# A change to a kernel

A Trainium2 kernel in raw Bass. Each change is traced through the code before it is run; then its result is given, and at the end why.

## The inputs

From the reference program:

~~~python
kernel_name = 'mk_decoder_preln_d1_seqx_r8_4acd30'
~~~

The reference program's inputs, by name, type and shape:

~~~text
x: float32 [32, 56, 256]
ctx_2048: float32 [32, 1500, 256]
mask_BxS2_ik0: int32 [32, 1500]
L0_attn_gamma: float32 [256]
L0_attn_Wq: float32 [256, 2048]
L0_attn_Wkv: float32 [256, 256]
L0_attn_Wo: float32 [2048, 256]
L0_xattn_Wq: float32 [256, 256]
L0_xattn_bq: float32 [256]
L0_xattn_Wk: float32 [256, 256]
L0_xattn_bk: float32 [256]
L0_xattn_Wv: float32 [256, 256]
L0_xattn_bv: float32 [256]
L0_xattn_Wo: float32 [256, 256]
L0_xattn_bo: float32 [256]
L0_xattn_ln_gamma: float32 [256]
L0_xattn_ln_beta: float32 [256]
L0_xattn_residual_scale: float32 []
L0_ffn_gate_w: float32 [1024, 256]
L0_ffn_gate_b: float32 [1024]
L0_ffn_val_w: float32 [1024, 256]
L0_ffn_val_b: float32 [1024]
L0_ffn_out_w: float32 [256, 1024]
L0_ffn_out_b: float32 [256]
~~~

## The kernel

This version passes the check below. Parts that the changes do not touch are left out, as marked.

~~~python
from contextlib import ExitStack
import numpy as np
import concourse.bass as bass
from concourse import mybir
from concourse.alu_op_type import AluOpType as ALU
F32 = mybir.dt.float32
F32R = mybir.dt.float32r
BF16 = mybir.dt.bfloat16
I32 = mybir.dt.int32
ACT = mybir.ActivationFunctionType
X = mybir.AxisListType.X
P = 128
BATCH, S, D = 32, 56, 256
T_CTX = 1500
DC = D // P
ROWS = 2 * S
PAIRS = BATCH // 2
AH, DH = 16, 128
XH, HD = 16, 16
HG, HJ = 4, 4
HR, HE = 4, 2
HID = 4 * D
EPS = 1e-5
GROUP = 4
GROUPS = BATCH // GROUP
GP = GROUP // 2
GR = GROUP * S
AU = AH // 2
# ... lines 29 to 34 stand in the diff
BC = T_CTX // CHUNK
BT = T_CTX // TILE
PC = 2 * BC
PT = 2 * BT
QW = DC * HE * S
NT = PT // 2
BN = BT // 2
# ... lines 42 to 45 left out
LIMIT_LO, LIMIT_HI = float(np.exp(-50.0)), float(np.exp(50.0))
def wait_apart(eng, sem, value, open_sem):
    if not isinstance(value, int):
        value = eng.to_reg(value)
    eng.wait_ge(open_sem, 1)
    eng.wait_ge(sem, value)
class Chain:
    def __init__(self, eng, sem, base=0):
        self.eng, self.sem, self.base, self.n = eng, sem, base, 0
    def inc(self, ins):
        self.n += 1
        ins.then_inc(self.sem, 1)
    def value(self):
        return self.base + self.n
    def wait(self):
        self.eng.wait_ge(self.sem, self.value())
# ... lines 62 to 69 stand in the diff
            return ctx.enter_context(nc.sbuf_tensor(name, shape, dt))
        def sem(name):
            return ctx.enter_context(nc.semaphore(name))
        w_q = sb("w_q", [P, DC, AH * DH])
        w_kv = sb("w_kv", [P, DC, 2 * DH])
        w_o = sb("w_o", [P, AH, D])
        w_xq = sb("w_xq", [P, DC, D])
        b_xq = sb("b_xq", [P, DC])
        gamma = sb("gamma", [P, DC])
        cos = sb("cos", [P, S])
        sin = sb("sin", [P, S])
# ... lines 81 to 87 stand in the diff
        moments = sb("moments", [ROWS, PAIRS, 2])
        var_eps = sb("var_eps", [ROWS, PAIRS])
        rstd = sb("rstd", [ROWS, PAIRS])
# ... lines 91 to 94 left out
        minus_half = sb("minus_half", [ROWS, PAIRS])
        normed = [sb(f"normed{n}", [ROWS, GP, D]) for n in range(2)]
        normed2 = sb("normed2", [ROWS, D])
        xnT = [sb(f"xnT{n}", [P, DC, GROUP, SP]) for n in range(2)]
# ... lines 99 to 105 stand in the diff
        masked = sb("masked", [P, AU, 2, S])
        maxima = sb("maxima", [P, AU, 2])
# ... lines 108 to 119 stand in the diff
        wq_in = [sem(f"wq_in{n}") for n in range(4)]
# ... lines 121 to 126 left out
        raw_used = sem("raw_used")
        var_ready = sem("var_ready")
        rstd_ready = sem("rstd_ready")
# ... lines 130 to 139 left out
        rot_ready = sem("rot_ready")
# ... lines 141 to 151 left out
        SMALL = 5
# ... lines 153 to 159 stand in the diff
            units += more[0:1]
# ... lines 161 to 182 left out
        @block.sync
# ... lines 184 to 197 stand in the diff
            for n, (src, how, _) in enumerate(W):
                if n:
                    sp.wait_ge(raw_used, n)
# ... lines 201 to 206 stand in the diff
            for n in range(2):
                nc.gpsimd.memset(xnT[n][:, :, :, S:SP], 0.0).then_inc(pads_set, 1)
            for n in range(2):
# ... lines 210 to 244 stand in the diff
                    sines(("kv", g + 2))
            power(PAIRS - 1)
        @block.vector
        def _(dve):
            chain = Chain(dve, step_a)
            def norm_stats(first, last):
                for p in range(first, last):
                    chain.inc(nc.vector.bn_stats(stats[:, p, :], rows[:, p, :]))
                chain.wait()
                for p in range(first, last):
                    chain.inc(nc.vector.bn_aggr(moments[:, p, :], stats[:, p, :]))
                chain.wait()
# ... lines 257 to 263 stand in the diff
                                            ALU.subtract, ALU.mult).then_inc(normed_ready, 1)
            def rotary(name):
# ... lines 266 to 276 left out
                chain.wait()
                nc.vector.sem_inc(free(name), 1)
# ... lines 279 to 289 stand in the diff
                chain.inc(nc.vector.tensor_tensor(
# ... lines 291 to 293 left out
                chain.wait()
# ... lines 295 to 317 left out
            def quantise(n, part):
# ... lines 319 to 330 left out
                elif part == 2:
                    chain.wait()
                    chain(nc.vector.tensor_scalar(w_raw[:, :], w_raw[:, :], -ROUND, -1.0, ALU.add, ALU.max))
                    nc.vector.tensor_scalar(W[n][2][:, :, :].rearrange("p c n -> p (c n)"), w_raw[:, :], 1.0, None, ALU.min)\
                      .then_inc(raw_used, 1)
            dve.wait_ge(x_in[0], 16)
            norm_stats(0, GP)
            norm_rows(0)
# ... lines 339 to 348 stand in the diff
                g, j = divmod(p, GP)
                more = [("q", g + 1, AU // 2 * j + k) for k in range(AU // 2)] if g + 1 < GROUPS else []
# ... lines 351 to 354 left out
                for name in more[1:2]:
# ... lines 356 to 361 stand in the diff
                if p:
# ... lines 363 to 367 left out
                for name in more[3:4]:
# ... lines 369 to 374 stand in the diff
        def _(act):
            def normed_out(g):
                name = ("norm", g)
                act.wait_ge(unit_filled, UNIT[name] + 1)
                for c in range(DC):
                    nc.scalar.activation(xnT[g % 2][:, c, :, 0:S],
                                         bank(name)[:, c * GR:(c + 1) * GR].rearrange("p (b s) -> p b s", s=S),
                                         ACT.Copy, scale=gamma[:, c:c + 1]).then_inc(xnT_ready, 1)
                act.wait_ge(xnT_ready, DC * (g + 1))
                nc.scalar.sem_inc(free(name), 1)
# ... lines 385 to 400 left out
            def probs_out(p, k):
                act.wait_ge(probs_turned, 2 * p + k + 1)
                nc.scalar.copy(probsT[k][:, :, :, :],
# ... lines 404 to 410 stand in the diff
                name = ("norm2", p)
                act.wait_ge(unit_filled, UNIT[name] + 1)
                nc.scalar.copy(xn2T[:, :, :].rearrange("p c s -> p (c s)"), bank(name)[:, 0:DC * ROWS]).then_inc(xn2T_ready, 1)
# ... lines 414 to 423 left out
            act.wait_ge(small_in, 16 * SMALL)
            act.wait_ge(pads_set, 5)
# ... lines 426 to 433 stand in the diff
                g, j = divmod(p, GP)
                more = [("q", g + 1, AU // 2 * j + k) for k in range(AU // 2)] if g + 1 < GROUPS else []
                for name in more[0:1]:
                    swap(name)
# ... lines 438 to 443 stand in the diff
                    swap(name)
# ... lines 445 to 462 left out
        def _(pe):
# ... lines 464 to 468 left out
            def norm_turn(g):
                to = begin(("norm", g))
                pe.wait_ge(normed_ready, GP * (g + 1))
                for c in range(DC):
                    for k in range(GP):
                        at = c * GR + k * ROWS
                        ins = nc.tensor.transpose(to[:, at:at + ROWS], normed[g % 2][:, k, c * P:(c + 1) * P],
                                                  ident[0:ROWS, 0:ROWS])
                ins.then_inc(unit_filled, 1)
# ... lines 478 to 490 left out
            def heads_q(g, u):
                to = begin(("q", g, u))
                pe.wait_ge(xnT_ready, DC * (g + 1))
                for h in range(2):
                    for c in range(DC):
                        at = (2 * u + h) * DH
                        ins = nc.tensor.matmul(to[:, h * GR:(h + 1) * GR].rearrange("p (b s) -> p b s", s=S),
                                               w_q[:, c, at:at + DH], xnT[g % 2][:, c, :, 0:S],
                                               start=(c == 0), stop=(c == DC - 1))
                ins.then_inc(unit_filled, 1)
# ... lines 501 to 533 left out
            def out_rows(p):
                to = begin(("y", p))
# ... lines 536 to 542 stand in the diff
                to = begin(("norm2", p))
# ... lines 544 to 557 left out
            def total(n):
# ... lines 559 to 561 left out
                nc.tensor.matmul(to[:, 0:1], ones[:, :], w_sum[:, n:n + 1], start=True, stop=True).then_inc(unit_filled, 1)
            pe.wait_ge(small_in, 16 * SMALL)
            norm_turn(0)
            pe.wait_ge(wkv_in, 16)
# ... lines 566 to 575 stand in the diff
                more = [AU // 2 * j + k for k in range(AU // 2)] if g + 1 < GROUPS else []
# ... lines 577 to 583 left out
                for u in more[1:2]:
                    heads_q(g + 1, u)
                if p in TOTALS:
# ... lines 587 to 598 stand in the diff
                    norm2_turn(p - 1)
                if j and g + 2 < GROUPS:
                    keys_values(g + 2)
            cross_q(PAIRS - 2)
# ... lines 603 to 609 stand in the diff
        def sb(name, shape, dt=F32):
# ... lines 611 to 639 stand in the diff
        stats = sb("stats_b", [ROWS, 6])
        moments = sb("moments_b", [ROWS, 2])
        var_eps = sb("var_eps_b", [ROWS, 1])
        rstd = sb("rstd_b", [ROWS, 1])
        minus_half = sb("minus_half_b", [ROWS, 1])
        amax = sb("amax", [ROWS, 2])
        quant = sb("quant", [ROWS, 2])
# ... lines 647 to 672 stand in the diff
        keys_ready = sem("keys_ready")
        vals_ready = sem("vals_ready")
        spread_ready = sem("spread_ready")
        scores_ready = sem("scores_ready")
        exps_ready = sem("exps_ready")
# ... lines 678 to 680 left out
        tail_step = sem("tail_step")
# ... lines 682 to 684 left out
        side_read = sem("side_read")
        heads_ready = sem("heads_ready")
        var_ready = sem("var_ready_b")
        rstd_ready = sem("rstd_ready_b")
        xq_ready = sem("xq_ready_b")
        gate_ready = sem("gate_ready")
        sig_ready = sem("sig_ready")
# ... lines 692 to 733 stand in the diff
            def body(i, first, last):
# ... lines 735 to 741 stand in the diff
            body(0, True, False)
# ... lines 743 to 746 left out
            sp.wait_ge(out_stored, 16 * PAIRS)
# ... lines 748 to 763 stand in the diff
                for k in range(DC):
                    nc.gpsimd.tensor_tensor(
                        spread[r][:, k, :, :],
                        queries[:, k, n * S:(n + 1) * S].unsqueeze(1).to_broadcast([P, HE, S]),
                        head_of[:, :].unsqueeze(2).to_broadcast([P, HE, S]), ALU.mult).then_inc(spread_ready, 1)
# ... lines 769 to 771 left out
            def body(i, first, last):
                for c in range(PC):
# ... lines 774 to 776 left out
                    if c == 0 and not first:
                        pool.wait_ge(scores_ready, NT * i)
# ... lines 779 to 781 left out
                        power(2 * (i - 1) + 1)
# ... lines 783 to 792 stand in the diff
            body(LAST, False, True)
            power(2 * LAST)
            power(2 * LAST + 1)
# ... lines 796 to 802 stand in the diff
                nc.scalar.activation(keys[r][:, p, :], proj_ps[p][:, 0:CHUNK], ACT.Identity,
                                     bias=b_k[:, p:p + 1]).then_inc(keys_ready, 1)
            def exp_twin(i, t, warm):
                act.wait_ge(scores_ready, NT * i + t + 1)
                if warm:
                    act.wait_ge(probs_used, NT * i + t - 1)
# ... lines 809 to 815 left out
            def body(i, first, last):
                for t in range(NT):
# ... lines 818 to 820 left out
                    if half == 0:
                        for p in range(DC):
                            if not (last and c == PC - 1):
                                keys_out(x + 1, p, (c + 1) % 2)
                            if not (last and c >= PC - 2):
# ... lines 826 to 837 stand in the diff
            for i in range(1, LAST):
                body(i, False, False)
            body(LAST, False, True)
            for k in range(2):
# ... lines 842 to 858 stand in the diff
                                      proj_ps[q][0:TILE, :].rearrange("p (k h d) -> p k h d", k=2, d=HD))\
                  .then_inc(vals_ready, 1)
            def limit(i, t, half):
                dve.wait_ge(exps_ready, NT * i + t + 1)
# ... lines 863 to 869 left out
            def divide(p, k):
                dve.wait_ge(sums_read, 2 * p + k + 1)
                chain = Chain(dve, div_step, 6 * p + 3 * k)
                chain(nc.vector.reciprocal(inv[:, k, :, :], sums[:, k, :, :]))
                nc.vector.sem_inc(inv_ready, 1)
                chain(nc.vector.stream_shuffle(inv[:, k, :, :].rearrange("p a s -> p (a s)"),
                                               inv[:, k, :, :].rearrange("p a s -> p (a s)"), SWAP))
                chain(nc.vector.tensor_tensor(heads[:, :, k, :], sums[:, k, :, :], inv[:, k, :, :], ALU.mult))
                nc.vector.tensor_tensor(heads[:, :, k, :], heads[:, :, k, :],
                                        b_v[:, :].unsqueeze(2).to_broadcast([P, HG, S]), ALU.add)\
                  .then_inc(heads_ready, 1)
            def side(p, n):
                dve.wait_ge(side_ready, SIDES * p + n + 1)
            def tail_steps(p, first):
# ... lines 884 to 897 stand in the diff
                    chain(nc.vector.tensor_scalar(delta[:, :], delta[:, :], moments[:, 0:1], rstd[:, 0:1],
                                                  ALU.subtract, ALU.mult))
# ... lines 900 to 906 stand in the diff
                    chain(nc.vector.tensor_scalar(amax[:, k:k + 1], amax[:, k:k + 1], 1e-5, None, ALU.max))
# ... lines 908 to 919 left out
                def rows_turned():
                    side(p, 1)
                    nc.vector.tensor_copy(xqT[:, :, :].rearrange("p c n -> p (c n)"),
                                          side_ps[:, 0:ROWS].bitcast(BF16)).then_inc(side_read, 1)
# ... lines 924 to 930 stand in the diff
                    nc.vector.sem_inc(side_read, 1)
# ... lines 932 to 938 stand in the diff
# ... lines 939 to 962 left out
            def body(i, first, last):
                tail = {} if first else tail_steps(i - 1, False)
                for t in range(NT):
# ... lines 966 to 973 left out
                    if t == BN + 1:
# ... lines 975 to 980 stand in the diff
# ... lines 981 to 987 left out
            body(LAST, False, True)
# ... lines 989 to 1001 stand in the diff
# ... lines 1002 to 1019 left out
            def scores(i, t, warm):
# ... lines 1021 to 1028 stand in the diff
                    for k in range(DC):
                        for r in range(HR):
                            to = half * QW + k * HE * S
# ... lines 1032 to 1055 left out
            def side(p, n, ready, value):
                if n:
                    pe.wait_ge(side_read, SIDES * p + n)
                pe.wait_ge(ready, value)
            def tail_steps(p):
# ... lines 1061 to 1066 left out
                def turn_rows():
                    side(p, 1, xq_ready, p + 1)
                    for c in range(DC):
                        ins = nc.tensor.transpose(side_ps[:, c * ROWS // 2:(c + 1) * ROWS // 2].bitcast(BF16),
# ... lines 1071 to 1079 stand in the diff
                    side(p, 6, hq_ready, p + 1)
# ... lines 1081 to 1092 left out
            def body(i, first, last):
                tail = {} if first else tail_steps(i - 1)
                for t in range(NT):
# ... lines 1096 to 1104 left out
                    if t:
# ... lines 1106 to 1114 stand in the diff
            for i in range(1, LAST):
# ... lines 1116 to 1120 left out
def build(nc, dram, out):
    ctx = ExitStack()
    with ctx:
        def sb(name, shape, dt=F32):
# ... lines 1125 to 1132 stand in the diff
    cos, sin = np.cos(angle).astype(np.float32).T, np.sin(angle).astype(np.float32).T
# ... lines 1134 to 1166 left out
    dram = {name: nc.dram_tensor(f"in_{name}", v.shape, mybir.dt.from_np(v.dtype), kind="ExternalInput").ap()
            for name, v in arrays.items()}
# ... lines 1169 to 1172 left out
~~~

## The check

Each version is built for the chip and then run in the instruction-level simulator with its race detector on. The run must end, and the outputs must be finite and agree with the reference within bounds. A version can fail by a data race, a semaphore race, a deadlock, NaN or inf, wrong values, a read of memory that it has not written, or a refusal by the build. The simulator fills memory that was never written with NaN and refuses most reads of bytes that still belong to an earlier tile.

## Change 1, to the kernel above

~~~diff
--- before.py
+++ after.py
@@ -29,6 +29,7 @@
 SP = 64
 RING = 3
 TOTALS = (3, 7, 11)
+N_EARLY = 11 + 2 * HJ
 TILE = 125
 CHUNK = 500
 CT = CHUNK // TILE
@@ -62,8 +63,9 @@
     def __call__(self, ins):
         self.inc(ins)
         self.wait()
-def block_a(nc, dram, keep):
+def block_a(nc, dram, keep, early):
     rows, queries, gate_q, val_q, out_q, w_scale = keep
+    w_raw = early.raw
     ctx = ExitStack()
     with ctx:
         def sb(name, shape, dt=F32):
@@ -81,7 +83,6 @@
         causal = sb("causal", [P, S])
         ident = sb("ident_a", [P, P])
         ones = sb("ones_a", [P, P])
-        w_raw = sb("w_raw", [P, DC * HID])
         w_sum = sb("w_sum", [P, 3])
         w_inv = sb("w_inv", [P, 3])
         stats = sb("stats", [ROWS, PAIRS, 6])
@@ -99,7 +100,6 @@
         xn2T = sb("xn2T", [P, DC, ROWS])
         swapped = [sb(f"swapped{n}", [P, 2 * GR]) for n in range(4)]
         by_cos = [sb(f"by_cos{n}", [P, 2 * GR]) for n in range(2)]
-        by_sin = [sb(f"by_sin{n}", [P, 2 * GR]) for n in range(2)]
         keyT = [sb(f"keyT{n}", [P, GROUP, S]) for n in range(2)]
         values = [sb(f"values{n}", [P, GP, DH]) for n in range(2)]
         qT = [sb(f"qT{n}", [P, AU, GROUP, 2, SP]) for n in range(2)]
@@ -108,12 +108,18 @@
         probs = sb("probs", [P, AU, 2, SP])
         sums = sb("sums", [P, AU, 2])
         probsT = [sb(f"probsT{n}", [P, AU // 2, 2, S]) for n in range(2)]
-        outT = [sb(f"outT{n}", [P, AH, ROWS]) for n in range(2)]
+        outT = sb("outT", [P, AH, ROWS])
         unit_ps = [ctx.enter_context(nc.psum_tensor(f"unit_ps{n}", [P, 512], F32)) for n in range(RING)]
         score_ps = ctx.enter_context(nc.psum_tensor("a_score_ps", [P, 2, 512], F32))
         turn_ps = ctx.enter_context(nc.psum_tensor("turn_ps", [P, AU // 2, P], F32))
         out_ps = ctx.enter_context(nc.psum_tensor("out_ps", [P, 2, 512], F32))
         x_in = [sem(f"x_in{n}") for n in range(2)]
+        early_zero = sem("early_zero")
+        early_w_in = sem("early_w_in")
+        early_in = sem("early_in")
+        early_ctx_in = [sem(f"early_ctx_in{n}") for n in range(2)]
+        early_high = sem("early_high")
+        early_w_high = sem("early_w_high")
         small_in = sem("small_in")
         small2_in = sem("small2_in")
         wkv_in = sem("wkv_in")
@@ -153,7 +159,9 @@
         SMALL2 = 2
         W = [(dram["ffn_gate_wT"], "(c p) n -> p c n", gate_q), (dram["ffn_val_wT"], "(c p) n -> p c n", val_q),
              (dram["ffn_out_wT"], "(c p) n -> p c n", out_q)]
-        units = [("norm", 0), ("kv", 0)] + [("q", 0, u) for u in range(AU)] + [("norm", 1), ("kv", 1)]
+        half = AU // 2
+        units = [("norm", 0), ("kv", 0)] + [("q", 0, u) for u in range(half)] + [("norm", 1)]
+        units += [("q", 0, u) for u in range(half, AU)] + [("kv", 1)]
         for p in range(PAIRS):
             g, j = divmod(p, GP)
             more = [("q", g + 1, AU // 2 * j + k) for k in range(AU // 2)] if g + 1 < GROUPS else []
@@ -184,14 +192,15 @@
         def _(sp):
             x = dram["x"].rearrange("(n r) d -> r n d", r=ROWS)
             w = dram["attn_Wq"].rearrange("(c p) n -> p c n", p=P)
-            sp.dma_start(rows[:, 0:GP, :], x[:, 0:GP, :]).then_inc(x_in[0], 16)
-            for to, of in ((ident, dram["c_ident"]), (gamma, dram["attn_gamma"]), (cos, dram["c_cos"]), (sin, dram["c_sin"]),
-                           (causal, dram["c_causal"])):
+            sp.dma_start(rows[:, 0:2 * GP, :], x[:, 0:2 * GP, :]).then_inc(x_in[0], 16)
+            for to, of in ((ident, dram["c_ident"]), (gamma, dram["attn_gamma"])):
                 sp.dma_start(to[:, :], of).then_inc(small_in, 16)
             sp.dma_start(w_kv[:, :, :], dram["attn_Wkv"].rearrange("(c p) n -> p c n", p=P)).then_inc(wkv_in, 16)
+            for to, of in ((cos, dram["c_cos"]), (sin, dram["c_sin"]), (causal, dram["c_causal"])):
+                sp.dma_start(to[:, :], of).then_inc(small_in, 16)
             for n in range(4):
                 sp.dma_start(w_q[:, :, 512 * n:512 * n + 512], w[:, :, 512 * n:512 * n + 512]).then_inc(wq_in[n], 16)
-            sp.dma_start(rows[:, GP:PAIRS, :], x[:, GP:PAIRS, :]).then_inc(x_in[1], 16)
+            sp.dma_start(rows[:, 2 * GP:PAIRS, :], x[:, 2 * GP:PAIRS, :]).then_inc(x_in[1], 16)
             sp.dma_start(w_o[:, :, :], dram["attn_Wo"].rearrange("(h p) n -> p h n", p=P)).then_inc(wo_in, 16)
             sp.dma_start(w_xq[:, :, :], dram["xattn_WqT"].rearrange("(c p) n -> p c n", p=P)).then_inc(small2_in, 16)
             sp.dma_start(b_xq[:, :], dram["xattn_bq"]).then_inc(small2_in, 16)
@@ -201,6 +210,17 @@
                 c = src.shape[0] // P
                 sp.dma_start(w_raw[:, :].rearrange("p (c n) -> p c n", c=c), src.rearrange(how, p=P))\
                   .then_inc(raw_in[n], 16)
+                if n == 0:
+                    for k, name in enumerate(("xattn_WkT", "xattn_WvT")):
+                        sp.dma_start(early.w_f[:, k, :, :], dram[name].rearrange("(c p) n -> p c n", p=P))\
+                          .then_inc(early_w_in, 16)
+                    sp.wait_ge(early_zero, 2)
+                    for to, of in early.loads(dram):
+                        sp.dma_start(to, of).then_inc(early_in, 16)
+            sp.wait_ge(raw_used, 3)
+            for c in range(2):
+                sp.dma_start(early.ring(c), context_chunk(dram, c)).then_inc(early_ctx_in[c], 16)
+            sp.wait_ge(early_ctx_in[1], 16)
         @block.gpsimd
         def _(pool):
             nc.gpsimd.memset(minus_half[:, :], -0.5).then_inc(ones_set, 1)
@@ -210,35 +230,45 @@
                 nc.gpsimd.memset(qT[n][:, :, :, :, S:SP], 0.0).then_inc(pads_set, 1)
             nc.gpsimd.memset(probs[:, :, :, S:SP], 0.0).then_inc(pads_set, 1)
             nc.gpsimd.memset(ones[:, :], 1.0).then_inc(ones_set, 1)
+            nc.gpsimd.memset(early.b_v[:, :], 0.0).then_inc(early_zero, 1)
+            nc.gpsimd.memset(early.w_xo[:, :, :], 0.0).then_inc(early_zero, 1)
             pool.wait_ge(ones_set, 2)
             def sines(name):
                 r = ROT[name]
                 w = GR if name[0] == "kv" else 2 * GR
                 pool.wait_ge(swap_ready, r + 1)
-                if r >= 2:
-                    pool.wait_ge(rot_ready, r - 1)
-                nc.gpsimd.tensor_tensor(by_sin[r % 2][:, 0:w].rearrange("p (n s) -> p n s", s=S),
+                nc.gpsimd.tensor_tensor(swapped[r % 4][:, 0:w].rearrange("p (n s) -> p n s", s=S),
                                         swapped[r % 4][:, 0:w].rearrange("p (n s) -> p n s", s=S),
                                         sin[:, :].unsqueeze(1).to_broadcast([P, w // S, S]), ALU.mult).then_inc(sin_ready, 1)
             def power(p):
                 pool.wait_ge(var2_ready, p + 1)
                 nc.gpsimd.tensor_tensor(rstd2[:, p:p + 1], var_eps2[:, p:p + 1], minus_half[:, p:p + 1], ALU.pow)\
                   .then_inc(rstd2_ready, 1)
+            def power1(g):
+                at = slice(GP * g, GP * g + GP)
+                pool.wait_ge(var_ready, g + 1)
+                nc.gpsimd.tensor_tensor(rstd[:, at], var_eps[:, at], minus_half[:, at], ALU.pow).then_inc(rstd_ready, 1)
             pool.wait_ge(small_in, 16 * SMALL)
-            for n, at in enumerate((slice(0, GP), slice(GP, PAIRS))):
-                pool.wait_ge(var_ready, n + 1)
-                nc.gpsimd.tensor_tensor(rstd[:, at], var_eps[:, at], minus_half[:, at], ALU.pow).then_inc(rstd_ready, 1)
-                if n == 0:
-                    sines(("kv", 0))
-            for name in [("q", 0, u) for u in range(AU)] + [("kv", 1)]:
-                sines(name)
+            power1(0)
+            sines(("kv", 0))
+            power1(1)
+            for u in range(AU):
+                sines(("q", 0, u))
+                if u == half - 1:
+                    power1(2)
+            sines(("kv", 1))
             for p in range(PAIRS):
                 g, j = divmod(p, GP)
                 more = [("q", g + 1, AU // 2 * j + k) for k in range(AU // 2)] if g + 1 < GROUPS else []
                 for name in more[0:2]:
                     sines(name)
+                if j and g + 3 < GROUPS:
+                    power1(g + 3)
                 if p:
                     power(p - 1)
+                if p == PAIRS - 1:
+                    early.split_low(nc, pool, early_high)
+                    early.spread_queries(nc, pool, queries)
                 for name in more[2:4]:
                     sines(name)
                 if j and g + 2 < GROUPS:
@@ -257,7 +287,7 @@
                 nc.vector.tensor_scalar(var_eps[:, first:last], moments[:, first:last, 1], 1.0 + EPS, EPS * EPS,
                                         ALU.mult, ALU.add).then_inc(var_ready, 1)
             def norm_rows(g):
-                dve.wait_ge(rstd_ready, 2 if g else 1)
+                dve.wait_ge(rstd_ready, g + 1)
                 for k in range(GP):
                     p = GP * g + k
                     nc.vector.tensor_scalar(normed[g % 2][:, k, :], rows[:, p, :], moments[:, p, 0:1], rstd[:, p:p + 1],
@@ -279,11 +309,11 @@
                 dve.wait_ge(sin_ready, r + 1)
                 if name[0] == "kv":
                     dst = keyT[g % 2][:, :, :].rearrange("p b s -> p (b s)")
-                    nc.vector.tensor_tensor(dst, by_cos[r % 2][:, 0:w], by_sin[r % 2][:, 0:w], ALU.add).then_inc(rot_ready, 1)
+                    nc.vector.tensor_tensor(dst, by_cos[r % 2][:, 0:w], swapped[r % 4][:, 0:w], ALU.add).then_inc(rot_ready, 1)
                 else:
                     dst = qT[g % 2][:, name[2], :, :, 0:S].rearrange("p b h s -> p h b s")
                     nc.vector.tensor_tensor(dst, by_cos[r % 2][:, :].rearrange("p (h b s) -> p h b s", h=2, s=S),
-                                            by_sin[r % 2][:, :].rearrange("p (h b s) -> p h b s", h=2, s=S),
+                                            swapped[r % 4][:, :].rearrange("p (h b s) -> p h b s", h=2, s=S),
                                             ALU.add).then_inc(rot_ready, 1)
             def less_max(p):
                 dve.wait_ge(scores_done, p + 1)
@@ -339,10 +369,14 @@
             dve.wait_ge(small_in, 16 * SMALL)
             dve.wait_ge(pads_set, 5)
             rotary(("kv", 0))
+            norm_stats(GP, 2 * GP)
+            rotary(("q", 0, 0))
+            norm_rows(1)
+            for u in range(1, half):
+                rotary(("q", 0, u))
             dve.wait_ge(x_in[1], 16)
-            norm_stats(GP, PAIRS)
-            norm_rows(1)
-            for u in range(AU):
+            norm_stats(2 * GP, 3 * GP)
+            for u in range(half, AU):
                 rotary(("q", 0, u))
             rotary(("kv", 1))
             for p in range(PAIRS):
@@ -356,6 +390,8 @@
                     rotary(name)
                 if j == 0 and g + 2 < GROUPS:
                     norm_rows(g + 2)
+                if j and g + 3 < GROUPS:
+                    norm_stats(GP * (g + 3), GP * (g + 4))
                 for n in range(3):
                     if p - TOTALS[n] in (-1, 0, 1):
                         quantise(n, p - TOTALS[n] + 1)
@@ -369,6 +405,8 @@
                     rotary(name)
                 if j and g + 2 < GROUPS:
                     rotary(("kv", g + 2))
+                if p == PAIRS - 1:
+                    early.set_up(nc, dve, chain, early_w_high, early_in)
             residual(PAIRS - 1)
             norm2_rows(PAIRS - 1)
         @block.scalar
@@ -404,7 +442,7 @@
                                turn_ps[:, :, :].rearrange("p u (h s) -> p u h s", h=2)[:, :, :, 0:S]).then_inc(probsT_ready, 1)
             def out_half(p, k, b):
                 act.wait_ge(pv_done, 2 * p + k + 1)
-                ins = nc.scalar.copy(outT[p % 2][:, AU * k:AU * (k + 1), b * S:(b + 1) * S],
+                ins = nc.scalar.copy(outT[:, AU * k:AU * (k + 1), b * S:(b + 1) * S],
                                      out_ps[:, b, 0:AU * S].rearrange("p (h s) -> p h s", s=S))
                 ins.then_inc(outT_ready, 1)
             def normed2_out(p):
@@ -426,8 +464,9 @@
             normed_out(0)
             swap(("kv", 0))
             for u in range(AU):
+                if u == half:
+                    normed_out(1)
                 swap(("q", 0, u))
-            normed_out(1)
             swap(("kv", 1))
             act.wait_ge(small2_in, 16 * SMALL2)
             for p in range(PAIRS):
@@ -438,6 +477,8 @@
                 if p >= 2:
                     queries_out(p - 2)
                 exps(p)
+                if p == PAIRS - 1:
+                    early.split_high(nc, act, early_w_in, early_w_high, early_ctx_in[0], early_high)
                 if j and g + 2 < GROUPS:
                     normed_out(g + 2)
                 for name in more[1:2]:
@@ -536,7 +577,7 @@
                 pe.wait_ge(wo_in, 16)
                 pe.wait_ge(outT_ready, 4 * (p + 1))
                 for h in range(AH):
-                    ins = nc.tensor.matmul(to[0:ROWS, 0:D], outT[p % 2][:, h, :], w_o[:, h, :], start=(h == 0),
+                    ins = nc.tensor.matmul(to[0:ROWS, 0:D], outT[:, h, :], w_o[:, h, :], start=(h == 0),
                                            stop=(h == AH - 1))
                 ins.then_inc(unit_filled, 1)
             def norm2_turn(p):
@@ -566,10 +607,11 @@
             pe.wait_ge(pads_set, 5)
             keys_values(0)
             for u in range(AU):
+                if u == half:
+                    norm_turn(1)
                 if u % 2 == 0:
                     pe.wait_ge(wq_in[u // 2], 16)
                 heads_q(0, u)
-            norm_turn(1)
             keys_values(1)
             for p in range(PAIRS):
                 g, j = divmod(p, GP)
@@ -587,12 +629,15 @@
                     total(TOTALS.index(p))
                 if p:
                     out_rows(p - 1)
+                if p == 0:
+                    for u in more[2:4]:
+                        heads_q(g + 1, u)
                 turn(p, 0)
-                for u in more[2:3]:
+                for u in more[2:3] if p else ():
                     heads_q(g + 1, u)
                 out_heads(p, 0)
                 turn(p, 1)
-                for u in more[3:4]:
+                for u in more[3:4] if p else ():
                     heads_q(g + 1, u)
                 out_heads(p, 1)
                 if p:
@@ -603,7 +648,81 @@
             out_rows(PAIRS - 1)
             norm2_turn(PAIRS - 1)
             cross_q(PAIRS - 1)
-def block_b(nc, dram, out, keep):
+def context_chunk(dram, x):
+    c = x % BC
+    return dram["ctxT"][x // BC].rearrange("(k p) t -> p k t", p=P)[:, :, c * CHUNK:(c + 1) * CHUNK]
+class Early:
+    def __init__(self, sb):
+        self.raw = sb("raw_early", [P, DC * HID])
+        self.w_h = sb("w_h", [P, 2, DC, D], F32R)
+        self.w_l = sb("w_l", [P, 2, DC, D], F32R)
+        self.w_f = sb("w_f", [P, 2, DC, D])
+        self.high = sb("high_early", [P, DC, CHUNK], F32R)
+        self.low = sb("low_early", [P, DC, CHUNK], F32R)
+        self.spread = [sb(f"spread{n}", [P, DC, HE, S]) for n in range(2)]
+        self.b_k = sb("b_k", [P, DC])
+        self.head_of = sb("head_of", [P, HE])
+        self.mask_i = sb("mask_i", [TILE, BATCH, BT], I32)
+        self.top = sb("top", [TILE, BATCH, BT])
+        self.ident_h = sb("ident_h", [P, P], BF16)
+        self.b_v = sb("b_v", [P, HG])
+        self.w_xo = sb("w_xo", [P, HG, D])
+        self.b_xo = sb("b_xo", [ROWS, D])
+        self.res = sb("res", [ROWS, 1])
+        self.ln_gamma = sb("ln_gamma", [ROWS, D])
+        self.ln_beta = sb("ln_beta", [ROWS, D])
+        self.gate_b = sb("gate_b", [ROWS, HID])
+        self.val_b = sb("val_b", [ROWS, HID])
+        self.out_b = sb("out_b", [ROWS, D])
+    def ring(self, n):
+        return self.raw[:, n * DC * CHUNK:(n + 1) * DC * CHUNK].rearrange("p (k t) -> p k t", k=DC)
+    def loads(self, dram):
+        pairs = [(self.mask_i[:, :, :], dram["mask"]),
+                 (self.b_k[:, :], dram["xattn_bk"]),
+                 (self.head_of[:, :], dram["c_head_of"]),
+                 (self.ident_h[:, :], dram["c_ident_h"]),
+                 (self.b_xo[:, :], dram["xattn_bo"].partition_broadcast(ROWS)),
+                 (self.res[:, :], dram["xattn_rs"].partition_broadcast(ROWS)),
+                 (self.ln_gamma[:, :], dram["xattn_gamma"].partition_broadcast(ROWS)),
+                 (self.ln_beta[:, :], dram["xattn_beta"].partition_broadcast(ROWS)),
+                 (self.gate_b[:, :], dram["ffn_gate_b"].partition_broadcast(ROWS)),
+                 (self.val_b[:, :], dram["ffn_val_b"].partition_broadcast(ROWS)),
+                 (self.out_b[:, :], dram["ffn_out_b"].partition_broadcast(ROWS))]
+        for j in range(HJ):
+            pairs += [(self.b_v[32 * j:32 * j + HD, :], dram["xattn_bv"][j]),
+                      (self.w_xo[32 * j:32 * j + HD, :, :],
+                       dram["xattn_WoT"].rearrange("(a j d) n -> j d a n", a=HG, j=HJ)[j])]
+        assert len(pairs) == N_EARLY
+        return pairs
+    def split_high(self, nc, act, w_in, w_high, ctx_in, high_ready):
+        act.wait_ge(w_in, 32)
+        for k in range(2):
+            nc.scalar.copy(self.w_h[:, k, :, :], self.w_f[:, k, :, :]).then_inc(w_high, 1)
+        act.wait_ge(ctx_in, 16)
+        for k in range(DC):
+            nc.scalar.copy(self.high[:, k, :], self.ring(0)[:, k, :]).then_inc(high_ready, 1)
+    def split_low(self, nc, pool, high_ready):
+        for k in range(DC):
+            pool.wait_ge(high_ready, k + 1)
+            nc.gpsimd.tensor_tensor(self.low[:, k, :], self.ring(0)[:, k, :], self.high[:, k, :].bitcast(F32), ALU.subtract)
+    def spread_queries(self, nc, pool, queries):
+        for n in range(2):
+            for k in range(DC):
+                nc.gpsimd.tensor_tensor(
+                    self.spread[n][:, k, :, :],
+                    queries[:, k, n * S:(n + 1) * S].unsqueeze(1).to_broadcast([P, HE, S]),
+                    self.head_of[:, :].unsqueeze(2).to_broadcast([P, HE, S]), ALU.mult)
+    def set_up(self, nc, dve, chain, w_high, loaded):
+        dve.wait_ge(w_high, 2)
+        for k in range(2):
+            nc.vector.tensor_tensor(self.w_l[:, k, :, :], self.w_f[:, k, :, :],
+                                    self.w_h[:, k, :, :].bitcast(F32), ALU.subtract)
+        dve.wait_ge(loaded, 16 * N_EARLY)
+        chain(nc.vector.tensor_scalar(self.top[:, :, :], self.mask_i[:, :, :], 0.5, LIMIT_HI, ALU.is_gt, ALU.mult))
+        chain.inc(nc.vector.tensor_scalar(self.top[:, :, :], self.top[:, :, :], LIMIT_LO, None, ALU.add))
+        chain(nc.vector.tensor_scalar(self.res[:, :], self.res[:, :], 0.0, 0.3, ALU.max, ALU.min))
+        chain.inc(nc.vector.tensor_scalar(self.b_xo[:, :], self.b_xo[:, :], self.res[:, 0:1], None, ALU.mult))
+def block_b(nc, dram, out, keep, early):
     rows, queries, gate_q, val_q, out_q, w_scale = keep
     ctx = ExitStack()
     with ctx:
@@ -611,29 +730,18 @@
             return ctx.enter_context(nc.sbuf_tensor(name, shape, dt))
         def sem(name):
             return ctx.enter_context(nc.semaphore(name))
-        raw = [sb(f"raw{n}", [P, DC, CHUNK]) for n in range(3)]
-        high = [sb(f"high{n}", [P, DC, CHUNK], F32R) for n in range(2)]
-        low = [sb(f"low{n}", [P, DC, CHUNK], F32R) for n in range(2)]
-        w_f = sb("w_f", [P, 2, DC, D])
-        w_h = sb("w_h", [P, 2, DC, D], F32R)
-        w_l = sb("w_l", [P, 2, DC, D], F32R)
-        b_k = sb("b_k", [P, DC])
+        raw = [early.ring(0), early.ring(1), sb("raw2", [P, DC, CHUNK])]
+        high = [early.high, sb("high1", [P, DC, CHUNK], F32R)]
+        low = [early.low, sb("low1", [P, DC, CHUNK], F32R)]
+        w_h, w_l, b_k, spread, top = early.w_h, early.w_l, early.b_k, early.spread, early.top
+        head_of, ident_h, b_v, w_xo, b_xo, res = early.head_of, early.ident_h, early.b_v, early.w_xo, early.b_xo, early.res
+        ln_gamma, ln_beta, gate_b, val_b, out_b = early.ln_gamma, early.ln_beta, early.gate_b, early.val_b, early.out_b
         keys = [sb(f"keys{n}", [P, DC, CHUNK]) for n in range(2)]
         vals = [sb(f"vals{n}", [TILE, CT, XH, VW]) for n in range(2)]
-        head_of = sb("head_of", [P, HE])
-        spread = [sb(f"spread{n}", [P, DC, HE, S]) for n in range(2)]
-        mask_i = sb("mask_i", [TILE, BATCH, BT], I32)
-        top = sb("top", [TILE, BATCH, BT])
         exps = [sb(f"exps{n}", [TILE, 2, HR, QW]) for n in range(2)]
         sums = sb("sums_b", [P, 2, HG, S])
         inv = sb("inv", [P, 2, HG, S])
         heads = sb("heads", [P, HG, 2, S])
-        b_v = sb("b_v", [P, HG])
-        w_xo = sb("w_xo", [P, HG, D])
-        b_xo = sb("b_xo", [ROWS, D])
-        res = sb("res", [ROWS, 1])
-        ln_gamma = sb("ln_gamma", [ROWS, D])
-        ln_beta = sb("ln_beta", [ROWS, D])
         delta = sb("delta", [ROWS, D])
         x3 = sb("x3", [ROWS, D])
         z3 = sb("z3", [ROWS, D])
@@ -647,26 +755,18 @@
         dequant = sb("dequant", [ROWS, 3])
         xq = sb("xq", [ROWS, D], BF16)
         xqT = sb("xqT", [P, DC, ROWS], BF16)
-        gate_b = sb("gate_b", [ROWS, HID])
-        val_b = sb("val_b", [ROWS, HID])
-        out_b = sb("out_b", [ROWS, D])
         gate = sb("gate", [ROWS, HID])
         sig = sb("sig", [ROWS, HID])
         hidden = sb("hidden", [ROWS, HID])
         hq = sb("hq", [ROWS, HID], BF16)
         hqT = sb("hqT", [P, HID // P, ROWS], BF16)
-        ident_h = sb("ident_h", [P, P], BF16)
         y_out = sb("y_out", [ROWS, D])
         score_ps = ctx.enter_context(nc.psum_tensor("score_ps", [P, HR, 512], F32))
         proj_ps = [ctx.enter_context(nc.psum_tensor(f"proj_ps{n}", [P, 512], F32)) for n in range(2)]
         sum_ps = ctx.enter_context(nc.psum_tensor("sum_ps", [P, HG, S], F32))
         side_ps = ctx.enter_context(nc.psum_tensor("side_ps", [P, 512], F32))
-        small_b = sem("small_b")
-        mask_in = sem("mask_in")
         ctx_in = [sem(f"ctx_in{n}") for n in range(3)]
-        setup = sem("setup")
         setup_p = sem("setup_p")
-        split_w = sem("split_w")
         high_ready = sem("high_ready")
         low_ready = sem("low_ready")
         piece_ready = sem("piece_ready")
@@ -692,42 +792,20 @@
         hq_ready = sem("hq_ready")
         out_ready = sem("out_ready")
         out_stored = sem("out_stored")
-        SMALL_B = [(w_f[:, 0, :, :], dram["xattn_WkT"].rearrange("(c p) n -> p c n", p=P)),
-                   (w_f[:, 1, :, :], dram["xattn_WvT"].rearrange("(c p) n -> p c n", p=P)),
-                   (b_k[:, :], dram["xattn_bk"]),
-                   (head_of[:, :], dram["c_head_of"]),
-                   (ident_h[:, :], dram["c_ident_h"]),
-                   (b_xo[:, :], dram["xattn_bo"].partition_broadcast(ROWS)),
-                   (res[:, :], dram["xattn_rs"].partition_broadcast(ROWS)),
-                   (ln_gamma[:, :], dram["xattn_gamma"].partition_broadcast(ROWS)),
-                   (ln_beta[:, :], dram["xattn_beta"].partition_broadcast(ROWS)),
-                   (gate_b[:, :], dram["ffn_gate_b"].partition_broadcast(ROWS)),
-                   (val_b[:, :], dram["ffn_val_b"].partition_broadcast(ROWS)),
-                   (out_b[:, :], dram["ffn_out_b"].partition_broadcast(ROWS))]
-        HEADS_B = []
-        for j in range(HJ):
-            HEADS_B += [(b_v[32 * j:32 * j + HD, :], dram["xattn_bv"][j]),
-                        (w_xo[32 * j:32 * j + HD, :, :],
-                         dram["xattn_WoT"].rearrange("(a j d) n -> j d a n", a=HG, j=HJ)[j])]
-        N_SMALL = 16 * (len(SMALL_B) + len(HEADS_B))
         LAST = PAIRS - 1
         SIDES = 8
+        def wait_chunk(eng, ring, load_n):
+            loads = load_n - 1 if ring < 2 else load_n
+            if loads:
+                eng.wait_ge(ctx_in[ring], 16 * loads)
+        def up_ps(p, n):
+            return score_ps[0:ROWS, n - 2, :] if p == LAST else side_ps[0:ROWS, :]
         block = ctx.enter_context(nc.Block())
         @block.sync
         def _(sp):
             def load(n, b, c):
-                sp.dma_start(raw[n][:, :, :], dram["ctxT"][b].rearrange("(k p) t -> p k t", p=P)
-                             [:, :, (c % BC) * CHUNK:(c % BC + 1) * CHUNK]).then_inc(ctx_in[n], 16)
-            sp.dma_start(w_f[:, 0, :, :], SMALL_B[0][1]).then_inc(small_b, 16)
-            sp.dma_start(w_f[:, 1, :, :], SMALL_B[1][1]).then_inc(small_b, 16)
-            sp.dma_start(mask_i[:, :, :], dram["mask"]).then_inc(mask_in, 16)
-            for c in range(3):
-                load(c, 0, c)
-            for to, of in SMALL_B[2:]:
-                sp.dma_start(to, of).then_inc(small_b, 16)
-            sp.wait_ge(setup_p, 3)
-            for to, of in HEADS_B:
-                sp.dma_start(to, of).then_inc(small_b, 16)
+                sp.dma_start(raw[n][:, :, :], context_chunk(dram, BC * b + c % BC)).then_inc(ctx_in[n], 16)
+            load(2, 0, 2)
             def store(p):
                 sp.wait_ge(out_ready, p + 1)
                 sp.dma_start(out[p * ROWS:(p + 1) * ROWS, :], y_out[:, :]).then_inc(out_stored, 16)
@@ -735,7 +813,8 @@
                 for c in range(PC):
                     if last and c >= 3:
                         break
-                    sp.wait_ge(low_ready, DC * (PC * i + c + 1))
+                    if PC * i + c:
+                        sp.wait_ge(low_ready, DC * (PC * i + c))
                     load(c % 3, 2 * i + 1 + c // BC, c)
                 if not first:
                     store(i - 1)
@@ -748,16 +827,13 @@
         @block.gpsimd
         def _(pool):
             nc.gpsimd.memset(minus_half[:, :], -0.5).then_inc(setup_p, 1)
-            nc.gpsimd.memset(b_v[:, :], 0.0).then_inc(setup_p, 1)
-            nc.gpsimd.memset(w_xo[:, :, :], 0.0).then_inc(setup_p, 1)
             for n in range(2):
                 nc.gpsimd.memset(vals[n][:, :, :, HD:VW], 1.0).then_inc(setup_p, 1)
-            pool.wait_ge(setup_p, 5)
-            pool.wait_ge(small_b, N_SMALL)
+            pool.wait_ge(setup_p, 3)
             def split_low(x, ring, load_n, r):
                 for k in range(DC):
-                    pool.wait_ge(high_ready, DC * x + k + 1)
-                    pool.wait_ge(ctx_in[ring], 16 * load_n)
+                    pool.wait_ge(high_ready, DC * (x - 1) + k + 1)
+                    wait_chunk(pool, ring, load_n)
                     nc.gpsimd.tensor_tensor(low[r][:, k, :], raw[ring][:, k, :], high[r][:, k, :].bitcast(F32),
                                             ALU.subtract).then_inc(low_ready, 1)
             def spread_queries(n, r):
@@ -783,10 +859,7 @@
                     if c == 3 and not last:
                         pool.wait_ge(scores_ready, NT * i + BN)
                         spread_queries(2 * i + 2, 0)
-            split_low(0, 0, 1, 0)
             split_low(1, 1, 1, 1)
-            spread_queries(0, 0)
-            spread_queries(1, 1)
             body(0, True, False)
             for i in range(1, LAST):
                 body(i, False, False)
@@ -796,7 +869,7 @@
         @block.scalar
         def _(act):
             def split_high(ring, load_n, r, k):
-                act.wait_ge(ctx_in[ring], 16 * load_n)
+                wait_chunk(act, ring, load_n)
                 nc.scalar.copy(high[r][:, k, :], raw[ring][:, k, :]).then_inc(high_ready, 1)
             def keys_out(x, p, r):
                 act.wait_ge(piece_ready, 4 * x + p + 1)
@@ -826,12 +899,8 @@
                                 split_high((c + 2) % 3, 2 * i + (c + 2) // 3 + 1, c % 2, p)
                     if not first and t in GATES:
                         gate_tanh(i - 1, GATES.index(t))
-            act.wait_ge(small_b, N_SMALL)
-            for k in range(2):
-                nc.scalar.copy(w_h[:, k, :, :], w_f[:, k, :, :]).then_inc(split_w, 1)
-            for x in range(2):
-                for k in range(DC):
-                    split_high(x, 1, x, k)
+            for k in range(DC):
+                split_high(1, 1, 1, k)
             for p in range(2):
                 keys_out(0, p, 0)
             body(0, True, False)
@@ -842,17 +911,6 @@
                 gate_tanh(LAST, k)
         @block.vector
         def _(dve):
-            dve.wait_ge(small_b, N_SMALL)
-            dve.wait_ge(split_w, 2)
-            for k in range(2):
-                nc.vector.tensor_tensor(w_l[:, k, :, :], w_f[:, k, :, :], w_h[:, k, :, :].bitcast(F32),
-                                        ALU.subtract).then_inc(split_w, 1)
-            dve.wait_ge(mask_in, 16)
-            chain = Chain(dve, setup)
-            chain(nc.vector.tensor_scalar(top[:, :, :], mask_i[:, :, :], 0.5, LIMIT_HI, ALU.is_gt, ALU.mult))
-            chain(nc.vector.tensor_scalar(top[:, :, :], top[:, :, :], LIMIT_LO, None, ALU.add))
-            chain(nc.vector.tensor_scalar(res[:, :], res[:, :], 0.0, 0.3, ALU.max, ALU.min))
-            chain(nc.vector.tensor_scalar(b_xo[:, :], b_xo[:, :], res[:, 0:1], None, ALU.mult))
             def values_copy(x, q, r):
                 dve.wait_ge(piece_ready, 4 * x + q + 3)
                 nc.vector.tensor_copy(vals[r][:, 2 * q:2 * q + 2, :, 0:HD],
@@ -884,14 +942,14 @@
                 chain = Chain(dve, tail_step, TAIL * p)
                 def moments_of(src):
                     chain.inc(nc.vector.bn_stats(stats[:, :], src))
-                    wait_apart(dve, tail_step, chain.value(), mask_in)
+                    chain.wait()
                     chain(nc.vector.bn_aggr(moments[:, :], stats[:, :]))
                     nc.vector.tensor_scalar(var_eps[:, :], moments[:, 1:2], EPS, None, ALU.add).then_inc(var_ready, 1)
                 def project():
                     side(p, 0)
                     nc.vector.scalar_tensor_tensor(delta[:, :], side_ps[0:ROWS, 0:D], res[:, 0:1], b_xo[:, :],
                                                    ALU.mult, ALU.add).then_inc(side_read, 1)
-                    wait_apart(dve, side_read, SIDES * p + 1, mask_in)
+                    dve.wait_ge(side_read, SIDES * p + 1)
                     moments_of(delta[:, :])
                 def add_delta():
                     dve.wait_ge(rstd_ready, 2 * p + 1)
@@ -900,7 +958,7 @@
                     chain(nc.vector.tensor_tensor(delta[:, :], delta[:, :], ln_gamma[:, :], ALU.mult))
                     chain(nc.vector.tensor_tensor(delta[:, :], delta[:, :], ln_beta[:, :], ALU.add))
                     chain.inc(nc.vector.tensor_tensor(x3[:, :], delta[:, :], rows[:, p, :], ALU.add))
-                    wait_apart(dve, tail_step, chain.value(), mask_in)
+                    chain.wait()
                     moments_of(x3[:, :])
                 def quantise(k, src, dst):
                     chain(nc.vector.tensor_reduce(amax[:, k:k + 1], src, X, ALU.max, apply_absolute_value=True))
@@ -924,7 +982,7 @@
                 def gates(k):
                     side(p, 2 + k)
                     chain.wait()
-                    nc.vector.scalar_tensor_tensor(gate[:, 512 * k:512 * k + 512], side_ps[0:ROWS, :], dequant[:, 0:1],
+                    nc.vector.scalar_tensor_tensor(gate[:, 512 * k:512 * k + 512], up_ps(p, 2 + k), dequant[:, 0:1],
                                                    gate_b[:, 512 * k:512 * k + 512], ALU.mult, ALU.add)\
                       .then_inc(gate_ready, 1)
                     dve.wait_ge(gate_ready, 2 * p + k + 1)
@@ -932,7 +990,7 @@
                 def values_(k):
                     side(p, 4 + k)
                     chain.inc(nc.vector.scalar_tensor_tensor(
-                        hidden[:, 512 * k:512 * k + 512], side_ps[0:ROWS, :], dequant[:, 1:2],
+                        hidden[:, 512 * k:512 * k + 512], up_ps(p, 4 + k), dequant[:, 1:2],
                         val_b[:, 512 * k:512 * k + 512], ALU.mult, ALU.add))
                     chain.wait()
                     nc.vector.sem_inc(side_read, 1)
@@ -975,6 +1033,8 @@
                         read_sums(i, 0)
                     if t in tail:
                         tail[t]()
+                    if last and t == BN + 3:
+                        divide(i, 0)
                     if half == 1 and not (last and c == PC - 1):
                         for q in range(2):
                             values_copy(PC * i + c + 1, q, (c + 1) % 2)
@@ -989,13 +1049,14 @@
             for half in range(2):
                 limit(LAST, NT - 1, half)
             read_sums(LAST, 1)
-            for step in tail_steps(LAST, False).values():
-                step()
+            for t, step in tail_steps(LAST, False).items():
+                if t:
+                    step()
         @block.tensor
         def _(pe):
             def piece(x, p, r, cold=False):
-                if p == 0:
-                    pe.wait_ge(low_ready, DC * (x + 1))
+                if p == 0 and x:
+                    pe.wait_ge(low_ready, DC * x)
                 if p >= 2:
                     pe.wait_ge(keys_ready, 2 * x + p - 1)
                 elif not cold:
@@ -1021,8 +1082,8 @@
                 c, at = t // 2, 2 * (t % 2)
                 if t % 2 == 0:
                     pe.wait_ge(keys_ready, 2 * (PC * i + c) + 2)
-                if t % BN == 0:
-                    pe.wait_ge(spread_ready, DC * (2 * i + t // BN + 1))
+                if t % BN == 0 and i:
+                    pe.wait_ge(spread_ready, DC * (2 * i + t // BN - 1))
                 if warm:
                     pe.wait_ge(exps_ready, NT * i + t)
                 for half in range(2):
@@ -1071,9 +1132,13 @@
                                                   xq[:, c * P:(c + 1) * P], ident_h[0:ROWS, 0:ROWS])
                     ins.then_inc(side_ready, 1)
                 def up(n, w, k):
-                    side(p, n, side_read, SIDES * p + 2)
+                    if p == LAST:
+                        pe.wait_ge(exps_ready, NT * PAIRS)
+                        pe.wait_ge(side_read, SIDES * p + 2)
+                    else:
+                        side(p, n, side_read, SIDES * p + 2)
                     for c in range(DC):
-                        ins = nc.tensor.matmul(side_ps[0:ROWS, :], xqT[:, c, :], w[:, c, 512 * k:512 * k + 512],
+                        ins = nc.tensor.matmul(up_ps(p, n), xqT[:, c, :], w[:, c, 512 * k:512 * k + 512],
                                                start=(c == 0), stop=(c == DC - 1))
                     ins.then_inc(side_ready, 1)
                 def turn_hidden():
@@ -1106,9 +1171,7 @@
                         add_up(i, t - 1, not first or t - 1 >= BN)
                     elif not first:
                         add_up(i - 1, NT - 1, True)
-            pe.wait_ge(split_w, 4)
-            pe.wait_ge(setup_p, 5)
-            pe.wait_ge(small_b, N_SMALL)
+            pe.wait_ge(setup_p, 3)
             for p in range(4):
                 piece(0, p, 0, cold=True)
             body(0, True, False)
@@ -1125,8 +1188,9 @@
             return ctx.enter_context(nc.sbuf_tensor(name, shape, dt))
         keep = (sb("rows", [ROWS, PAIRS, D]), sb("queries", [P, DC, BATCH * S]), sb("gate_q", [P, DC, HID], BF16),
                 sb("val_q", [P, DC, HID], BF16), sb("out_q", [P, HID // P, D], BF16), sb("w_scale", [P, 3]))
-        block_a(nc, dram, keep)
-        block_b(nc, dram, out, keep)
+        early = Early(sb)
+        block_a(nc, dram, keep, early)
+        block_b(nc, dram, out, keep, early)
 def constants():
     inv_freq = (1.0 / np.float32(10000.0) ** (np.arange(0, DH, 2, dtype=np.float32) / np.float32(DH))).astype(np.float32)
     angle = np.arange(S, dtype=np.float32)[:, None] * inv_freq[None, :]
~~~

### Trace

1. The diff, in order.
- N_EARLY = 11 + 2*HJ = 19. w_raw moves to early.raw; by_sin is dropped and outT becomes single. Seven early_* semaphores are new.
- The units order changes. SP splits x at 2*GP, reorders the small loads, and adds the w_f, early and context loads.
- Pool: two memsets, sines in place in swapped, power1(g), split_low and spread_queries at p == 15.
- DVE: norm_stats per group, rotary reads swapped, set_up at p == 15.
- ACT: normed_out(1) moves, split_high is added. PE: norm_turn(1) and two heads_q calls move.
- Class Early is new. Block B drops its setup, shifts its ctx_in, low_ready, high_ready and spread_ready counts, replaces wait_apart, and in the last tail uses score_ps through up_ps and an earlier divide.

2. Space. Bytes per partition: keep is 16384 + 14336 + 3*4096 + 12 = 43020. Early is 8192 raw + 12288 weights + 8000 high/low + 1792 spread + 3072 mask/top + 4096 w_xo + 8192 gate_b/val_b + 2048 ln + 1024 out_b + 1024 b_xo + about 292 small = 50020. Block A is about 38600 of weights and constants, 76032 of normed through outT, and about 1340 of statistics, part of them hidden. The sum is about 209000 against the about 208 KiB that the Trainium skill's SBUF page calls usable. It is near, but it fits on the printed lines.

3. Does ring(n) stay inside early.raw? It spans 2*2*500 = 2000 floats of 2048. It overwrites w_raw, and SP waits `raw_used, 3`, which the last DVE read of the third quantise part raises. This is closed.

4. Single outT: can ACT write pair p over what PE still reads for p-1? out_half waits `pv_done, 2 * p + k + 1`. PE issues out_rows(p - 1) before turn(p, 0) and out_heads(p, 0), and matmuls complete in program order. So for p = 1 the reads of out_rows(0) are over. For p = 15 the same order holds.

5. Sines in place: Pool writes swapped[r % 4] after swap_ready r+1, and DVE reads after sin_ready r+1. ACT's refill for r+4 needs rot_ready r+1. The wait in swap is in lines left out, so this stays undecided.

6. Normalisation order. var_ready 1 comes from norm_stats(0, GP), 2 after rotary kv0, 3 after rotary of q 3. Pool runs power1(0), sines kv0, power1(1), q 0..3, power1(2). DVE's norm_rows(1) wants rstd_ready 2, which Pool gives before q 0 sines. At p = 1, norm_stats covers group 3, rows 6 to 7, and power1(3) follows more[0:2]. norm_rows(3) at p = 2 waits 4. At p = 9, g = 4, group 7 is the last. All match.

7. Units. PE now issues norm0, kv0, q0..q3, norm1, q4..q7, kv1, which is the new units order. norm1 sits at index 6, in the bank of q1, freed by DVE's rotary of q 1, which follows norm_rows(1) and needs nothing later from PE. At p = 0 the two heads come before turn; the fourth needs the bank of the first, whose freeing does not depend on turn by the printed lines.

8. Early weights. w_f is loaded with early_w_in 32; ACT waits 32 and raises w_high twice; DVE waits 2, then reads w_f and w_h. For b_v and w_xo, SP waits early_zero 2 before their loads. DVE waits 16*19 = 304 and the pairs list has 11 + 8 = 19. mask_i, res and b_xo are covered by that wait.

9. Pool's early work. split_low waits high_ready k+1. ACT raised it after ctx_in 16, so ring(0) is ordered through ACT. Then spread_queries reads `queries[:, k, n * S:(n + 1) * S]` and `self.head_of[:, :]`. queries columns 0..111 come from queries_out(0), which ACT runs at p == 2, ahead of its high_ready increments. head_of is written by the DMA `sp.dma_start(to, of).then_inc(early_in, 16)`. Which wait on Pool covers that DMA?

10. Pool's waits before that read are small_in, swap_ready, var_ready, var2_ready and early_high. spread_queries has none of its own, and takes no semaphore but queries. The only wait on early_in is DVE's in set_up, placed after DVE's work of p = 15; Pool's power(14) needs var2_ready 15, raised before set_up. ACT waits early_w_in and early_ctx_in[0], never early_in. SP never waits early_in before the context loads either; it waits raw_used. Thus no chain of waits reaches head_of's completion.

11. Could the later context DMA on the same queue imply it? SP issues head_of long before context chunk 0, and ACT waits for chunk 0. The Trainium skill's DMA page says completion is not FIFO per issuing engine, and that only the full completion semaphore of a transfer shows that its data landed. Issue order therefore does not close it. The old Pool code held `pool.wait_ge(small_b, N_SMALL)`, which covered head_of; it was removed with the block. The access is a write by DMA and a read by GpSimd with nothing between them.

12. Block B counts. Chunk 0 is split already, so high_ready and low_ready run one chunk behind: split_low(1) waits 1 and 2; piece(1) waits low_ready 2; SP's load at x = 1 waits low_ready 2; x = 95 would wait 190. ctx_in for rings 0 and 1 is one load fewer, ring 2 unchanged. spread_ready at i = 1, t = 0 waits 2*(2-1) = 2, the first spread in B. These agree. Chunk 1 is waited for by SP at block A's end.

13. Last tail. n = 2..5 selects score_ps banks 0..3, and PE waits exps_ready NT*PAIRS first, so all exps have read them. DVE waits side_ready per n. divide(15, 0) moves to BN+3, and key 0 is skipped later. No conflict appears in the printed lines.

14. Weighing: the counts and the space close. The head_of read in Pool's spread_queries lacks any ordering with its load, on every schedule, even though in time the load would normally land far earlier, so values would look right. The swap wait is only a hidden possibility. The forecast is a data race on head_of in block A, reported by the detector.

Verdict before the run: it fails with a data race (chance of passing: 14 in 100).

### Result

The version passed the check. It also gave the right result on a Trainium2 chip.

## Why change 1 passed

A near version failed with a semaphore race:

~~~text
SemaphoreRace: Activation (I-1941) waits for semaphore $105 early_ctx_in >= 16, which can be met by SP (I-95) (incremented it to 16) and also by SP (I-96) (incremented it to 32): on hardware the wait may pass after either.
~~~

From that version to this one:

~~~diff
--- before.py
+++ after.py
@@ -118,5 +118,5 @@
         early_w_in = sem("early_w_in")
         early_in = sem("early_in")
-        early_ctx_in = sem("early_ctx_in")
+        early_ctx_in = [sem(f"early_ctx_in{n}") for n in range(2)]
         early_high = sem("early_high")
         early_w_high = sem("early_w_high")
@@ -220,6 +220,6 @@
             sp.wait_ge(raw_used, 3)
             for c in range(2):
-                sp.dma_start(early.ring(c), context_chunk(dram, c)).then_inc(early_ctx_in, 16)
-            sp.wait_ge(early_ctx_in, 32)
+                sp.dma_start(early.ring(c), context_chunk(dram, c)).then_inc(early_ctx_in[c], 16)
+            sp.wait_ge(early_ctx_in[1], 16)
         @block.gpsimd
         def _(pool):
@@ -479,5 +479,5 @@
                 exps(p)
                 if p == PAIRS - 1:
-                    early.split_high(nc, act, early_w_in, early_w_high, early_ctx_in, early_high)
+                    early.split_high(nc, act, early_w_in, early_w_high, early_ctx_in[0], early_high)
                 if j and g + 2 < GROUPS:
                     normed_out(g + 2)
~~~

The near version shows the fragile place. With one `early_ctx_in` for both context loads, the message says ACT's wait for 16 "can be met by" I-95 and "also by" I-96. The Trainium skill's DMA page gives the chip side: completions of two DMAs in flight on one semaphore add up, so 16 need not mean that chunk 0 has landed. Here `.then_inc(early_ctx_in[c], 16)` gives each chunk its own semaphore. `act.wait_ge(ctx_in, 16)` receives `early_ctx_in[0]`, so only chunk 0 can meet it, and `sp.wait_ge(early_ctx_in[1], 16)` covers chunk 1 before block B.

The same wait likely carries Pool's read of `self.head_of[:, :]`, which has no wait on `early_in`. SP issues head_of's load before chunk 0. By the skill page, an increment lands only after every earlier write from its SDMA engine, and a 128-partition load uses 16 engines. The full 16 on `early_ctx_in[0]` therefore implies that head_of has landed. ACT then raises `early_high`, and Pool waits for `k + 1` before `spread_queries`. The rule that the near run bears out is the message's (a wait that can be met by one load's increment and also by another's may pass after either); for head_of the skill page's strongly ordered increment is the likely one. How the detector models the head_of order is not printed; it only reported nothing.

The trace in hindsight. Step 11 went wrong. It cited the rule that completion is not FIFO per issuing engine and concluded "Issue order therefore does not close it". The page's example is a later k = 1 DMA against an earlier k = 16 one; here the later transfer uses all 16 engines. Both head_of (`[P, HE]`) and `context_chunk` have 128 partitions in their slowest dimension, so chunk 0's full count covers the earlier load on every engine. Step 10's "no chain of waits reaches head_of's completion" falls with it: the chain is `early_ctx_in[0]`, ACT, `early_high`, Pool. Its list of Pool's waits also leaves out `pool.wait_ge(ones_set, 2)`, which does not bear on head_of. Step 14's "on every schedule" was too strong as well. The passing version does not have the fault named.

Step 9 passed over ACT's wait for 16 without asking why each context chunk has its own semaphore, the point on which the near version failed. The space fits, and the block B counts recount correctly.

To carry over. When a load's own wait is missing, check whether a later load, issued after it on the same queue and using all 16 SDMA engines, is awaited in full on a semaphore of its own before calling the read unordered. When two such loads are in flight, check that a wait for the first count cannot be met by the second.
